# A change to a kernel

A Trainium2 kernel in raw Bass. Each change is traced through the code before it is run; then its result is given, and at the end why.

## The inputs

From the reference program:

~~~python
kernel_name = 'mk_cond_seq_d2_seqx_r4_e687b3'
~~~

The reference program's inputs, by name, type and shape:

~~~text
x: float32 [8, 512, 256]
cond_1024: float32 [8, 256]
L0_cond_Wqkv: float32 [256, 768]
L0_cond_Wproj: float32 [256, 256]
L0_cond_bproj: float32 [256]
L0_cond_W1: float32 [256, 1024]
L0_cond_b1: float32 [1024]
L0_cond_W2: float32 [1024, 256]
L0_cond_b2: float32 [256]
L0_cond_g1: float32 [256]
L0_cond_be1: float32 [256]
L0_cond_g2: float32 [256]
L0_cond_be2: float32 [256]
L0_cond_Wada: float32 [256, 1536]
L0_cond_bada: float32 [1536]
L1_cond_ln_g: float32 [256]
L1_cond_ln_b: float32 [256]
L1_cond_Wg: float32 [256, 256]
L1_cond_bg: float32 [256]
L1_cond_Wb: float32 [256, 256]
L1_cond_bb: float32 [256]
L1_cond_Wqkv: float32 [768, 256]
L1_cond_bqkv: float32 [768]
L1_cond_Wp: float32 [256, 256]
L1_cond_bp: float32 [256]
L1_cond_W1: float32 [1024, 256]
L1_cond_b1: float32 [1024]
L1_cond_W2: float32 [256, 1024]
L1_cond_b2: float32 [256]
~~~

## The kernel

This version passes the check below. Parts that the changes do not touch are left out, as marked.

~~~python
from contextlib import ExitStack
import concourse.bass as bass
import numpy as np
from concourse import mybir
F32 = mybir.dt.float32
BF16 = mybir.dt.bfloat16
ALU = mybir.AluOpType
ACT = mybir.ActivationFunctionType
AX = mybir.AxisListType
P = 128
B, T, D = 8, 512, 256
H = 16
HD = D // H
F = 4 * D
EPS = 1e-5
TT = T // P
KT = D // P
FT = F // P
GROUPS = H // 4
CUTS = 6
CUT_ROWS = CUTS * HD
ALL_ROWS = CUT_ROWS + 3
Q_PARTS = (0, 0, 0, 1, 1, 2)
K_PARTS = (0, 1, 2, 0, 1, 0)
VW = HD + 1
VROW = H * VW + 16
STEPS = GROUPS * TT
# ... lines 28 to 50 stand in the diff
        "scale0": {"scale": 1}, "scale1": {"scale": 1},
        "keep0": {"keep": 1, "x_in": 1}, "close1": {"close": 1}, "stat_a": {},
        "stackq0": {}, "stackq1": {}, "stackk0": {"stack0": 1}, "stackk1": {"stack1": 1}}
# ... lines 54 to 65 stand in the diff
        self.eng, self.i, self.passed, self.registers = eng, i, passed, {}
    def apart(self):
        self.eng.sem_inc(self.passed, 1)
    def value(self, per, fixed):
        if per not in self.registers:
            pair = self.eng.alloc_register(f"grown_{per}"), self.eng.alloc_register(f"value_{per}")
            self.registers[per] = pair
            self.apart()
            self.eng.reg_mul(pair[0], self.i, per)
        grown, value = self.registers[per]
# ... lines 76 to 79 left out
class Count:
    def __init__(self):
        self.n, self.start, self.loop, self.per = 0, 0, None, 0
    def enter(self, loop, first, per):
        self.start, self.n, self.loop, self.first, self.per = self.n, 0, loop, first, per
    def leave(self, passes):
        assert self.n == self.per, (self.n, self.per)
        self.n, self.loop = self.start + passes * self.per, None
    def at(self, times=1, add=0):
        if self.loop is None:
            return self.n * times + add
        fixed = (self.start - self.first * self.per + self.n) * times + add
        return self.loop, self.per * times, fixed
    def index(self):
# ... lines 94 to 103 stand in the diff
FIRST_FULL, LAST_FULL = 3, B - 2
def wait(eng, sem, value, apart=False):
    if isinstance(value, int):
        if value > 0:
            eng.wait_ge(sem, value)
        return
    loop, per, fixed = value
    assert FIRST_FULL * per + fixed > 0, (per, fixed)
    eng.wait_ge(sem, loop.value(per, fixed))
    if apart:
        loop.apart()
def run_passes(eng, work, passed):
    at = {name: Count() for name in COUNTS}
    at["x_in"].n = 1
    for chunk in FIRST:
        do_chunk(at, work, chunk, 0)
    for i in range(FIRST_FULL):
        one_pass(at, work, i, i)
    with eng.Fori(FIRST_FULL, LAST_FULL + 1) as i:
# ... lines 123 to 125 left out
        one_pass(at, work, i, None)
    for name in COUNTS:
        at[name].leave(LAST_FULL + 1 - FIRST_FULL)
    for i in range(LAST_FULL + 1, B + 2):
        one_pass(at, work, i, i)
    return at
def do_chunk(at, work, chunk, b):
    work(at, "chunk", chunk, b)
    for name, n in ADDS[chunk].items():
        at[name].n += n
# ... lines 136 to 163 stand in the diff
    with ctx:
        def sb(name, shape, dt=F32):
            return ctx.enter_context(nc.sbuf_tensor(name, shape, dt))
        def pb(name, shape, dt=F32):
            return ctx.enter_context(nc.psum_tensor(name, shape, dt))
        def sem(name):
            return ctx.enter_context(nc.semaphore(name))
        WQKV = [sb("WQKV0", [P, KT, 3 * D]), sb("WQKV1", [P, KT, 3 * D])]
        WP = [sb("WP0", [P, KT, D]), sb("WP1", [P, KT, D])]
        W1 = sb("W1", [P, KT, F])
        W2 = sb("W2", [P, FT, D])
        B1 = sb("B1", [P, FT])
# ... lines 176 to 178 left out
        QS = [sb("QS0", [P, H, T], BF16), sb("QS1", [P, H, T], BF16)]
        KS = [sb("KS0", [P, H, T], BF16), sb("KS1", [P, H, T], BF16)]
        V = [sb("V0", [P, TT, VROW]), sb("V1", [P, TT, VROW])]
        E = sb("E", [P, 2, 4, T])
        HID = sb("HID", [P, FT, T])
        OE = sb("OE", [P, GROUPS, T])
        OC = sb("OC", [P, KT, T])
        RB = sb("RB", [P, KT, T])
        RS = sb("RS", [P, T // 8])
        RR = sb("RR", [P, T // 8])
# ... lines 189 to 195 left out
        XT = sb("XT", [P, KT, T])
        X32 = sb("X32", [P, 2, T])
        PART = sb("PART", [P, 2, 3, 2, T], BF16)
        ROW0 = sb("ROW0", [P, 4, D])
        ROW1 = sb("ROW1", [P, 2, D])
        NT = sb("NT", [3 * H, T], BF16)
        MX = sb("MX", [P, TT, H])
        MR = sb("MR", [P, TT, H])
        NMP = sb("NMP", [P, TT, 3, H], BF16)
# ... lines 205 to 209 left out
        FM = sb("FM", [P, len(BY_FEATURE) * KT, B])
        ID32 = sb("ID32", [P, P])
        ID16 = sb("ID16", [P, P], BF16)
        CAUSAL = sb("CAUSAL", [P, P], BF16)
        CAUSAL_T = sb("CAUSAL_T", [P, P], BF16)
        CT = sb("CT", [P, KT, B])
        CE = sb("CE", [P, KT, B])
        CS = sb("CS", [P, KT, B])
        WADA = HID[:, 0:6, :].rearrange("p a b -> p (a b)").rearrange("p (k n) -> p k n", k=KT)
        WGB = E[:, 0, 0:2, :]
        MODS = OE[0:B, 0:3, :].rearrange("p a b -> p (a b)")
        GB = OE[0:B, 3, :]
        ROWS = QS[0].bitcast(F32)[0:B, 0:10, :]
        VEC = QS[1].bitcast(F32)[0:B, :, :].rearrange("p a b -> p (a b)")
        SC = [pb(f"SC{i}", [P, T]) for i in range(3)]
        DN = [pb(f"DN{i}", [P, T]) for i in range(2)]
        SX = [pb(f"SX{i}", [P, T]) for i in range(2)]
        OP = pb("OP", [P, T])
        sums_dram = nc.dram_tensor("recip_sums", (4, GROUPS, T), F32, kind="Internal").ap()
        rows_dram = nc.dram_tensor("row_vectors", (B, 6, D), F32, kind="Internal").ap()
# ... lines 230 to 237 left out
        dense_full = sem("dense_full")
        dense_done = sem("dense_done")
        head_full = sem("head_full")
        exp_done = sem("exp_done")
        scan_full = sem("scan_full")
        scan_done = sem("scan_done")
# ... lines 244 to 247 left out
        norm_dve = sem("norm_dve")
        high_dve = sem("high_dve")
        cut_pool = sem("cut_pool")
        max_pool = sem("max_pool")
        max_dma = [sem("max_dma0"), sem("max_dma1")]
        stack_dma = [sem("stack_dma0"), sem("stack_dma1")]
# ... lines 254 to 266 left out
        passed = {name: sem(f"passed_{name}") for name in ("sp", "pool", "act", "dve", "pe")}
        block = ctx.enter_context(nc.Block())
        @block.sync
        def _(sp):
# ... lines 271 to 282 left out
            sp.dma_start(W1[:], w1.rearrange("(k p) n -> p k n", p=P)).then_inc(other_load, 16)
            sp.dma_start(W2[:], w2.rearrange("(k p) n -> p k n", p=P)).then_inc(other_load, 16)
            sp.dma_start(WQKV[1][:], wqkv1.rearrange("(k p) n -> p k n", p=P)).then_inc(other_load, 16)
            sp.dma_start(WP[1][:], wp1.rearrange("(k p) n -> p k n", p=P)).then_inc(other_load, 16)
            with nc.allow_non_contiguous_dma(reason="small bias vectors by feature"):
                sp.dma_start(B1[:], b1.rearrange("(k p) -> p k", p=P)).then_inc(other_load, 16)
# ... lines 289 to 294 left out
            def work(at, kind, what, b):
                if kind != "chunk":
                    return
                if what in ("pack0", "pack1"):
                    wait(sp, out_done, at["group"].at(), apart=True)
                    wait(sp, dense_full, at["dense"].at(), apart=True)
# ... lines 301 to 305 left out
                elif what in ("recip0", "recip1"):
# ... lines 307 to 312 left out
                    for j in range(4):
                        sp.dma_start(RB[64 * (j % 2):64 * (j % 2) + 64, j // 2, :],
                                     sums_dram[j].unsqueeze(0).to_broadcast([HD, GROUPS, T]))\
                            .then_inc(spread_dma, 16)
                    if what == "recip0":
                        wait(sp, bias_pool, at["bias"].at(), apart=True)
                        wait(sp, res_dve, at["res"].at(), apart=True)
                        sp.dma_start(ROW0[:], rows_dram[bass.ds(b, 1), 0:4, :].to_broadcast([P, 4, D]))\
                            .then_inc(row0_dma, 16)
                    else:
                        wait(sp, close_pool, at["close"].at(3), apart=True)
                        sp.dma_start(ROW1[:], rows_dram[bass.ds(b, 1), 4:6, :].to_broadcast([P, 2, D]))\
                            .then_inc(row1_dma, 16)
                elif what == "keep0":
                    wait(sp, keep_dve, at["keep"].at(1, 1), apart=True)
                    if not isinstance(b, int) or b + 1 < B:
                        sp.dma_start(XIN[:], x[bass.ds(b + 1, 1)].rearrange("a (t p) d -> p (a t) d", p=P))\
                            .then_inc(x_dma, 16)
                elif what == "close1":
                    wait(sp, close_pool, at["close"].at(3, 3), apart=True)
                    sp.dma_start(out[bass.ds(b, 1)].rearrange("a (t p) d -> p (a t) d", p=P), OUT[:])\
# ... lines 334 to 341 stand in the diff
                        sp.dma_start((QS, KS)[side][n][HD * r:HD * r + HD, :, :],
                                     PART[:, side, (Q_PARTS, K_PARTS)[side][r], :, :])\
                            .then_inc(stack_dma[n], 16)
            run_passes(sp, work, passed["sp"])
            sp.wait_ge(store_dma, 16 * B)
        @block.gpsimd
        def _(pool):
            g = nc.gpsimd
            g.memset(ID32[:], 0.0).then_inc(consts, 1)
            g.memset(ID16[:], 0.0).then_inc(consts, 1)
            g.memset(CAUSAL[:], 0.0).then_inc(consts, 1)
            g.memset(CAUSAL_T[:], 0.0).then_inc(consts, 1)
            pool.wait_ge(consts, 4)
            for m in (ID32, ID16):
                g.affine_select(out=m[:], in_=m[:], compare_op=ALU.not_equal, fill=1.0, base=0,
                                pattern=[[-1, P]], channel_multiplier=1).then_inc(consts, 1)
            g.affine_select(out=CAUSAL[:], in_=CAUSAL[:], compare_op=ALU.is_ge, fill=MASKED, base=0,
                            pattern=[[-1, P]], channel_multiplier=1).then_inc(consts, 1)
            g.affine_select(out=CAUSAL_T[:], in_=CAUSAL_T[:], compare_op=ALU.is_ge, fill=MASKED, base=0,
                            pattern=[[1, P]], channel_multiplier=-1).then_inc(consts, 1)
            g.memset(HALF[:], -0.5).then_inc(consts, 1)
            g.memset(V[0][:], 1.0).then_inc(consts, 1)
            g.memset(V[1][:], float(D) ** 0.5).then_inc(consts, 1)
            pool.wait_ge(consts, N_CONSTS - 2)
            g.memset(KS[0][CUT_ROWS:ALL_ROWS, :, :], 1.0).then_inc(consts, 1)
            pool.wait_ge(consts, N_CONSTS - 1)
            g.memset(KS[1][CUT_ROWS:ALL_ROWS, :, :], 1.0).then_inc(consts, 1)
            pool.wait_ge(consts, N_CONSTS)
# ... lines 370 to 395 stand in the diff
                    g.tensor_scalar(NMP[:, :, 0, :], MX[:], 1.0, 0.0, ALU.mult, ALU.add).then_inc(max_pool, 1)
                    wait(pool, max_pool, m.at(4, 1), apart=True)
                    g.tensor_tensor(MR[:], MX[:], NMP[:, :, 0, :], ALU.subtract).then_inc(max_pool, 1)
                    wait(pool, max_pool, m.at(4, 2), apart=True)
                    g.tensor_scalar(NMP[:, :, 1, :], MR[:], 1.0, 0.0, ALU.mult, ALU.add).then_inc(max_pool, 1)
                    wait(pool, max_pool, m.at(4, 3), apart=True)
                    g.tensor_tensor(NMP[:, :, 2, :], MR[:], NMP[:, :, 1, :], ALU.subtract).then_inc(max_pool, 1)
                elif what == "recip0":
                    wait(pool, row0_dma, at["rows0"].at(16, 16), apart=True)
                    wait(pool, keep_dve, at["keep"].at(), apart=True)
                    g.tensor_tensor(XR[:], XR[:], ROW0[:, 1:2, :].to_broadcast([P, TT, D]), ALU.add)\
                        .then_inc(bias_pool, 1)
                elif what == "hold1":
                    wait(pool, res_dve, at["res"].at(), apart=True)
                    wait(pool, other_load, 16 * N_LOAD, apart=True)
                    wait(pool, dense_done, at["dense"].at(), apart=True)
                    g.tensor_tensor(RH[:], R1[:], BP1[:].unsqueeze(1).to_broadcast([P, TT, D]), ALU.add)\
                        .then_inc(hold_pool, 1)
                elif what == "close1":
                    c = at["close"]
                    wait(pool, norm_dve, at["norm"].at(4), apart=True)
                    wait(pool, row1_dma, at["rows1"].at(16), apart=True)
# ... lines 418 to 420 left out
                        .then_inc(close_pool, 1)
                    wait(pool, close_pool, c.at(3, 2), apart=True)
                    g.tensor_tensor(OUT[:], OUT[:], TMP[:], ALU.add).then_inc(close_pool, 1)
            run_passes(pool, work, passed["pool"])
        @block.scalar
        def _(act):
            a = nc.scalar
            act.wait_ge(first_load, 16 * N_FIRST_LOAD)
            a.activation(CE[:], CT[:], ACT.Exp, scale=-1.0).then_inc(set_act, 1)
# ... lines 430 to 439 stand in the diff
                            wait(act, pv_done, at["step"].at(1, -1))
                        wait(act, head_full, at["head"].at(1, j + 1))
                        a.activation(E[:, at["step"].index() % 2, j, lo:T], SC[(4 * s + j) % 3][:, lo:T],
                                     ACT.Exp, scale=HD ** -0.5 if attend == 0 else 1.0)\
                            .then_inc(exp_done, 1)
                    return
                if kind != "chunk":
                    return
                c = at["dense"]
                def bank(k):
                    wait(act, dense_full, c.at(1, k + 1))
                    return DN[(c.index() + k) % 2]
                if what in ("turn_a", "turn_m", "turn_1"):
                    first = {"turn_a": 0, "turn_m": 2, "turn_1": 4}[what]
                    for ft in range(KT):
                        a.activation(XT[:, ft, :], bank(ft)[:], ACT.Identity,
                                     scale=FM[:, first * KT + ft, bass.ds(b, 1)],
                                     bias=FM[:, (first + 1) * KT + ft, bass.ds(b, 1)])\
# ... lines 458 to 465 stand in the diff
                        else:
# ... lines 467 to 477 stand in the diff
                    wait(act, max_dma[0], at["max0"].at(16))
                    wait(act, max_dma[1], at["max1"].at(16))
                    a.activation(NT[:], psum.bitcast(BF16)[0:3 * H, 0:T], ACT.Copy).then_inc(dense_done, 1)
                    wait(act, dense_done, c.at(1, 1))
                    act.dma_start(QS[n][CUT_ROWS:ALL_ROWS, :, :], NT[:]).then_inc(max_dma[n], 16)
            run_passes(act, work, passed["act"])
        @block.vector
        def _(dve):
            v = nc.vector
            done = [0]
            def then(ins):
                done[0] += 1
                ins.then_inc(set_dve, 1)
# ... lines 491 to 497 left out
            assert n == SILU_READY
            dve.wait_ge(first_load, 16 * N_FIRST_LOAD)
            for c in range(3):
                dve.wait_ge(set_pe, c + 1)
                then(v.tensor_tensor(MODS[:, c * T:c * T + T], SC[c][0:B, :], VEC[:, c * T:c * T + T], ALU.add))
# ... lines 503 to 521 left out
            n = then(v.scalar_tensor_tensor(ROWS[:, SHIFT_M, :], scale_m, 1.0, be2, ALU.add, ALU.mult))
            dve.wait_ge(set_dve, n)
            for row, plus in ((SHIFT1, beta), (SHIFT_A, shift_a), (SHIFT_M, shift_m)):
                n = then(v.tensor_tensor(ROWS[:, row, :], ROWS[:, row, :], plus, ALU.add))
            assert n == ROWS_READY
            dve.wait_ge(set_pe, 5)
            n = then(v.tensor_copy(FM[:], SX[0][:, 0:len(BY_FEATURE) * KT * B]
                                   .rearrange("p (k b) -> p k b", b=B)))
            assert n == FM_READY
# ... lines 531 to 542 stand in the diff
                v.tensor_copy(OE[:, g, :], OP[:]).then_inc(out_done, 1)
            def stats(at, src):
                c = at["norm"]
                for t in range(TT):
                    v.bn_stats(STAT[:, t, :], src[:, t, :]).then_inc(stat_dve, 1)
                wait(dve, stat_dve, c.at(9, 4), apart=True)
                for t in range(TT):
                    v.bn_aggr(MV[:, t, :], STAT[:, t, :]).then_inc(stat_dve, 1)
# ... lines 551 to 572 stand in the diff
                    return
                c = at["dense"]
                def bank(k):
                    wait(dve, dense_full, c.at(1, k + 1))
                    return DN[(c.index() + k) % 2]
                if what == "stat_a":
                    wait(dve, x_dma, at["x_in"].at(16))
                    stats(at, XIN)
                elif what in ("norm_a", "norm_m", "norm_1", "norm_o"):
                    src = {"norm_a": XIN, "norm_m": XR, "norm_1": R1, "norm_o": TMP}[what]
                    dst = OUT if what == "norm_o" else XN
                    wait(dve, rstd_pool, at["norm"].at(1, 1))
                    if what == "norm_o":
                        wait(dve, store_dma, at["close"].at(16))
                    else:
                        wait(dve, dense_full, c.at())
                    for t in range(TT):
                        v.tensor_scalar(dst[:, t, :], src[:, t, :], MV[:, t, 0:1], RSTD[:, t:t + 1],
                                        ALU.subtract, ALU.mult).then_inc(norm_dve, 1)
                elif what in ("q0", "k0", "q1", "k1"):
                    side = "qk".index(what[0])
# ... lines 594 to 600 stand in the diff
                        psum = bank(tp)[:].rearrange("p (t h d) -> p t h d", t=2, d=HD)
                        for t in range(2):
                            dst = V[n][:, 2 * tp + t, 0:H * VW].rearrange("p (h e) -> p h e", e=VW)[:, :, 0:HD]
                            if n == 0:
                                ins = v.tensor_copy(dst, psum[:, t])
                            else:
# ... lines 607 to 621 stand in the diff
                                        ROW0[:, gate:gate + 1, :].to_broadcast([P, 2, D]), ALU.mult)\
                            .then_inc(dense_done, 1)
# ... lines 624 to 630 stand in the diff
                    wait(dve, hold_pool, at["hold"].at())
                    for tp in range(2):
                        v.tensor_tensor(TMP[:, 2 * tp:2 * tp + 2, :], bank(tp)[:].rearrange("p (t d) -> p t d", d=D),
                                        RH[:, 2 * tp:2 * tp + 2, :], ALU.add).then_inc(dense_done, 1)
                    wait(dve, dense_done, c.at(1, 2))
                    stats(at, TMP)
                elif what in ("recip0", "recip1"):
                    wait(dve, compact_dma, at["pack"].at(80))
                    wait(dve, recip_dma, at["sums"].at(16))
                    v.reciprocal(RR[:], RS[:]).then_inc(recip_dve, 1)
                elif what in ("scale0", "scale1"):
                    wait(dve, spread_dma, at["sums"].at(64))
                    v.tensor_tensor(OC[:], OC[:], RB[:], ALU.mult).then_inc(scaled_dve, 1)
                elif what == "keep0":
                    wait(dve, x_dma, at["x_in"].at(16))
                    v.tensor_copy(XR[:], XIN[:]).then_inc(keep_dve, 1)
            run_passes(dve, work, passed["dve"])
        @block.tensor
        def _(pe):
            t_ = nc.tensor
            pe.wait_ge(first_load, 16 * N_FIRST_LOAD)
            pe.wait_ge(set_dve, SILU_READY)
            for c in range(3):
                for k in range(KT):
                    ins = t_.matmul(SC[c][0:B, :], CS[:, k, :], WADA[:, k, c * T:c * T + T],
                                    start=k == 0, stop=k == KT - 1)
                ins.then_inc(set_pe, 1)
            for k in range(KT):
                ins = t_.matmul(OP[0:B, :], CT[:, k, :], WGB[:, k, :], start=k == 0, stop=k == KT - 1)
            ins.then_inc(set_pe, 1)
            pe.wait_ge(consts, N_CONSTS)
            pe.wait_ge(set_dve, ROWS_READY)
            for n, row in enumerate(BY_FEATURE):
                for ft in range(KT):
                    c = (n * KT + ft) * B
                    ins = t_.transpose(SX[0][:, c:c + B], ROWS[:, row, ft * P:ft * P + P], ID32[0:B, 0:B])
            ins.then_inc(set_pe, 1)
            pe.wait_ge(set_dve, FM_READY)
            pe.wait_ge(other_load, 16 * N_LOAD)
            marks = {}
            def pv(at, attend, s):
                g, kt = s // TT, s % TT
                lo = P * kt if attend == 0 else 0
                wait(pe, exp_done, at["head"].at())
                if s == 0:
                    wait(pe, dense_done, at["dense"].at())
                if kt == 0:
                    wait(pe, out_done, at["group"].at())
                for j in range(4):
                    h = 4 * g + j
                    ins = t_.matmul(OP[32 * j:32 * j + 32, lo:T], V[attend][:, kt, h * VW:h * VW + 32],
                                    E[:, (at["step"].index() - 1) % 2, j, lo:T],
                                    start=kt == 0, stop=kt == TT - 1)
                ins.then_inc(pv_done, 1)
            def score_t(at, attend, s, j):
                g, kt = s // TT, s % TT
                h = 4 * g + j
                lo = P * kt if attend == 0 else 0
                u = 4 * s + j
                wait(pe, exp_done, at["head"].at(1, j if u == 0 else j - 2))
                ins = t_.matmul(SC[u % 3][:, lo:T], KS[attend][0:ALL_ROWS, h, kt * P:kt * P + P],
                                QS[attend][0:ALL_ROWS, h, lo:T], start=True, stop=attend == 1)
# ... lines 693 to 730 stand in the diff
                    return
                c = at["dense"]
                def bank(k):
                    wait(pe, dense_done, c.at(1, k - 1))
# ... lines 735 to 750 stand in the diff
                elif what in ("q0", "k0", "q1", "k1"):
                    side, n = "qk".index(what[0]), int(what[1])
                    wait(pe, dense_done, marks["xt"])
                    for t in range(2):
                        psum = bank(t)
                        for kt in range(KT):
                            lo = (2 * side + t) * P
                            ins = t_.matmul(psum[:], WQKV[n][:, kt, lo:lo + P], XT[:, kt, :],
                                            start=kt == 0, stop=kt == KT - 1)
                        ins.then_inc(dense_full, 1)
                elif what in ("v0", "v1"):
                    n = int(what[-1])
                    for tp in range(2):
                        by_token(tp, XT, lambda kt: WQKV[n][:, kt, 2 * D:3 * D], (2 * tp, 2 * tp + 1), KT)
                elif what in ("proj0", "proj1"):
                    n = int(what[-1])
# ... lines 767 to 786 stand in the diff
                    for qt in range(TT):
                        ins = t_.transpose(psum[0:3 * H, qt * P:qt * P + P],
                                           NMP[:, qt, :, :].rearrange("p a h -> p (a h)"), ID16[:])
                    ins.then_inc(dense_full, 1)
            run_passes(pe, work, passed["pe"])
SILU_READY, ROWS_READY, FM_READY = 3, 20, 21
N_FIRST_LOAD, N_LOAD = 16, 8
N_CONSTS = 13
_SHAPE = (B, T, D)
def kernel(**inputs):
    import concourse.bacc as bacc
    from concourse.bass_utils import run_bass_kernel_spmd
    a = {k: np.asarray(v) for k, v in inputs.items()}
    def qk_order(w):
        return w.reshape(-1, H // 2, 2, HD).transpose(0, 2, 3, 1).reshape(-1, D)
# ... lines 802 to 804 left out
    w1 = a["L1_cond_Wqkv"].reshape(H, HD, 3, D).transpose(2, 3, 0, 1).reshape(3, D, D)
    bq1 = a["L1_cond_bqkv"].reshape(H, HD, 3).transpose(2, 0, 1).reshape(3, D)
    arrays = {
        "x": a["x"],
        "cond_t": a["cond_1024"].T,
# ... lines 810 to 815 left out
        "wp1": out_order(a["L1_cond_Wp"].T),
        "wgb1": np.concatenate([a["L1_cond_Wg"].T, a["L1_cond_Wb"].T], axis=1),
# ... lines 818 to 825 left out
    arrays = {f"in_{k}": np.ascontiguousarray(v) for k, v in arrays.items()}
    nc = bacc.Bacc("TRN2", target_bir_lowering=False, num_devices=1, dynamic_dma_scratch_size=1024)
    args = {k: nc.dram_tensor(k, v.shape, mybir.dt.from_np(v.dtype), kind="ExternalInput").ap()
            for k, v in arrays.items()}
    names = list(args)
    out = nc.dram_tensor("out", _SHAPE, F32, kind="ExternalOutput").ap()
# ... lines 832 to 834 left out
~~~

## The check

Each version is built for the chip and then run in the instruction-level simulator with its race detector on. The run must end, and the outputs must be finite and agree with the reference within bounds. A version can fail by a data race, a semaphore race, a deadlock, NaN or inf, wrong values, a read of memory that it has not written, or a refusal by the build. The simulator fills memory that was never written with NaN and refuses most reads of bytes that still belong to an earlier tile. The race detector takes semaphore waits and drains, with what follows from them, as order. Queue order serves between TensorE's matmuls and transposes, except in the row-tile case below; on another engine it does not order a compute instruction's write after an earlier compute instruction's read, whatever the distance. It also counts as data races, when nothing orders them, two engines on one PSUM bank and 32-partition quadrant, reads included; two matmuls from different row tiles of one tiling mode into one bank and quadrant; and two Pool instructions in which different Q7 cores both read or both write the same 16 partitions, the cores being counted from each operand's start partition. A wait on an engine's compute instruction covers its earlier compute instructions. Most reads of SBUF or PSUM bytes last written under another tensor's name are refused, padding included.

## Change 1, to the kernel above

~~~diff
--- before.py
+++ after.py
@@ -28,23 +28,23 @@
 MASKED = -3.0e38
 GATE_A, GATE_A_BIAS, GATE_M, GATE_M_BIAS, NORM1, SHIFT1, NORM_A, SHIFT_A, NORM_M, SHIFT_M = range(10)
 BY_FEATURE = (NORM_A, SHIFT_A, NORM_M, SHIFT_M, NORM1, SHIFT1)
-SLOT_X = {0: ("recip0",), 1: ("stackk0", "v0"), 2: ("hold1",), 3: ("scale0",), 4: ("proj0",),
-          5: ("norm_m", "turn_m"), 6: ("up_a",), 8: ("up_b",), 9: ("down_a",), 11: ("down_b", "keep0"),
-          12: ("norm_1", "turn_1"), 14: ("q1",), 15: ("max0",)}
-AFTER_X = ("pack1", "stackq1", "k1")
-SLOT_Y = {0: ("stat_a", "recip1"), 1: ("stackk1", "v1", "norm_a"), 2: ("turn_a",), 3: ("scale1",),
-          4: ("proj1",), 6: ("norm_o", "close1"), 9: ("q0",), 15: ("max1",)}
-AFTER_Y = ("pack0", "stackq0", "k0")
-BEHIND = {"recip0": 1, "hold1": 2, "scale0": 1, "proj0": 1, "norm_m": 1, "turn_m": 1, "up_a": 1,
-          "up_b": 1, "down_a": 1, "down_b": 1, "keep0": 0, "norm_1": 1, "turn_1": 1, "q1": 1, "k1": 1,
-          "v1": 1, "stackq1": 1, "stackk1": 1, "max0": 0, "pack1": 2, "recip1": 2, "scale1": 2,
-          "proj1": 2, "norm_o": 2, "close1": 2, "stat_a": -1, "norm_a": -1, "turn_a": -1, "q0": -1,
-          "k0": -1, "stackq0": -1, "stackk0": 0, "v0": 0, "pack0": 0, "max1": 1}
-SCAN_X = [()] * 3 + [(0,), (1, 2), (3,), (4,), (5, 6), (7,), (8, 9), (10,), (11, 12), (13,), (14, 15)] + [()] * 2
-SCAN_Y = [()] * 3 + [(0,), (1, 2), (3,), (4, 5), (6,), (7, 8), (9,), (10, 11), (12,), (13,), (14,), (15,), ()]
-FIRST = ("stat_a", "norm_a", "turn_a", "q0", "stackq0", "k0")
-ADDS = {"proj0": {"dense": 2, "res": 2}, "proj1": {"dense": 2}, "down_a": {"dense": 1, "res": 1},
-        "down_b": {"dense": 1, "res": 1}, "up_a": {"dense": 4}, "up_b": {"dense": 4},
+SLOT_X = """
+    A recip0 A stackk0 A hold1 A A A scale0 proj0 norm_m A A turn_m s s up_0 s up_1 s up_2 s up_3 s
+    A s up_4 s up_5 s up_6 s up_7 s A s down_0 s s down_1 s A s s down_2 s s down_3 keep0 norm_1
+    s A s s A s s turn_1 s s s s s s s s nm0 A q1 A max0 k1 A last stackq1 stackk1 pack1 v1 stat_a
+    norm_a""".split()
+SLOT_Y = """
+    A turn_a A recip1 A q0 A s A s s scale1 A s s A proj1 s norm_o close1 s s s A s s s A s s s A s s s
+    A k0 s s s A s s s A s s s A s s s A s s nm1 A max1 last pack0 stackq0 v0""".split()
+BEHIND = {"recip0": 1, "hold1": 2, "scale0": 1, "proj0": 1, "norm_m": 1, "turn_m": 1, "keep0": 0,
+          "norm_1": 1, "turn_1": 1, "q1": 1, "k1": 1, "v1": 1, "stackq1": 1, "stackk1": 1,
+          "nm0": 0, "max0": 0, "pack1": 2, "recip1": 2, "scale1": 2, "proj1": 2, "norm_o": 2,
+          "close1": 2, "stat_a": -1, "norm_a": -1, "turn_a": -1, "q0": -1, "k0": -1, "stackq0": -1,
+          "stackk0": 0, "v0": -1, "pack0": 0, "nm1": 1, "max1": 1,
+          **{f"up_{n}": 1 for n in range(FT)}, **{f"down_{n}": 1 for n in range(TT)}}
+FIRST = ("stat_a", "norm_a", "turn_a", "q0", "k0", "stackq0", "v0")
+ADDS = {"proj0": {"dense": 2, "res": 2}, "proj1": {"dense": 2}, "down_0": {}, "down_2": {},
+        "down_1": {"dense": 1, "res": 1}, "down_3": {"dense": 1, "res": 1}, "nm0": {}, "nm1": {},
         "max0": {"dense": 1, "maxima": 1, "max0": 1}, "max1": {"dense": 1, "maxima": 1, "max1": 1},
         "hold1": {"hold": 1}, "recip0": {"sums": 1, "rows0": 1, "bias": 1},
         "recip1": {"sums": 1, "rows1": 1}, "pack0": {"pack": 1}, "pack1": {"pack": 1},
@@ -54,12 +54,14 @@
 for _n in ("turn_m", "turn_1", "turn_a", "v0", "v1"):
     ADDS[_n] = {"dense": 2}
 for _n in ("q0", "k0", "q1", "k1"):
-    ADDS[_n] = {"dense": 2, "cut": 1}
+    ADDS[_n] = {"dense": 2, "high": 4, "low": 0} if _n == "k1" else {"dense": 2, "high": 1, "low": 3}
+for _n in range(FT):
+    ADDS[f"up_{_n}"] = {"dense": 1}
 for _n in ("norm_m", "norm_1", "norm_a", "norm_o"):
     ADDS[_n] = {"norm": 1}
 ADDS["norm_m"]["bias"] = 1
 COUNTS = ("dense", "res", "bias", "maxima", "max0", "max1", "hold", "pack", "sums", "scale", "rows0",
-          "rows1", "keep", "x_in", "close", "stack0", "stack1", "cut", "norm", "head", "step", "group",
+          "rows1", "keep", "x_in", "close", "stack0", "stack1", "high", "low", "norm", "head", "step", "group",
           "scan")
 class Loop:
     def __init__(self, eng, i, passed):
@@ -94,10 +96,11 @@
         return self.n if self.loop is None else self.start + self.n
 def per_pass():
     per = dict.fromkeys(COUNTS, 0)
-    for slot in (*SLOT_X.values(), AFTER_X, *SLOT_Y.values(), AFTER_Y):
-        for chunk in slot:
-            for name, n in ADDS[chunk].items():
-                per[name] += n
+    for chunk in SLOT_X + SLOT_Y:
+        for name, n in ADDS.get(chunk, {}).items():
+            per[name] += n
+    for slot in (SLOT_X, SLOT_Y):
+        assert slot.count("A") == STEPS and slot.count("s") == H * TT // 2, (slot.count("A"), slot.count("s"))
     per.update(head=2 * 4 * STEPS, step=2 * STEPS, group=2 * GROUPS, scan=2 * H * TT)
     return per
 PER = per_pass()
@@ -136,28 +139,28 @@
 def one_pass(at, work, i, number):
     def live(behind):
         return number is None or 0 <= number - behind < B
-    for slot, after, attend, scan, heads in (
-        (SLOT_X, AFTER_X, 1, 0, SCAN_X),
-        (SLOT_Y, AFTER_Y, 0, 1, SCAN_Y),
-    ):
-        attending = live(2 if attend else 0)
-        scanning = live(1 if scan else 0)
-        for s in range(STEPS):
-            work(at, "step", (s, attend if attending else None, scan, heads[s] if scanning else ()), i)
-            if attending:
-                at["head"].n += 4
-                at["step"].n += 1
-                at["group"].n += s > 0 and s % TT == 0
-            at["scan"].n += TT * len(heads[s]) if scanning else 0
-            for chunk in slot.get(s, ()):
-                if live(BEHIND[chunk]):
-                    do_chunk(at, work, chunk, i - BEHIND[chunk])
-        if attending:
-            work(at, "last", attend, i)
-            at["group"].n += 1
-        for chunk in after:
-            if live(BEHIND[chunk]):
-                do_chunk(at, work, chunk, i - BEHIND[chunk])
+    for slot, attend, layer in ((SLOT_X, 1, 0), (SLOT_Y, 0, 1)):
+        attending, scanning = live(2 if attend else 0), live(1 if layer else 0)
+        step = half = 0
+        for what in slot:
+            if what == "A":
+                if attending:
+                    work(at, "attend", (step, attend), i)
+                    at["head"].n += 4
+                    at["step"].n += 1
+                    at["group"].n += step > 0 and step % TT == 0
+                    step += 1
+            elif what == "s":
+                if scanning:
+                    work(at, "scan", (layer, half // 2, 2 * (half % 2)), i)
+                    at["scan"].n += 2
+                    half += 1
+            elif what == "last":
+                if attending:
+                    work(at, "last", attend, i)
+                    at["group"].n += 1
+            elif live(BEHIND[what]):
+                do_chunk(at, work, what, i - BEHIND[what])
 def two_layers(nc, x, cond_t, wqkv0, wproj0, w1, w2, wada, wqkv1, wp1, wgb1, b1, b_qk1, bv1, bp1,
                vectors, out):
     ctx = ExitStack()
@@ -334,8 +337,8 @@
                         .then_inc(store_dma, 16)
                 elif what in ("stackq0", "stackq1", "stackk0", "stackk1"):
                     n, side = int(what[-1]), "qk".index(what[5])
-                    wait(sp, high_dve, at["cut"].at(), apart=True)
-                    wait(sp, cut_pool, at["cut"].at(3), apart=True)
+                    wait(sp, high_dve, at["high"].at(), apart=True)
+                    wait(sp, cut_pool, at["low"].at(), apart=True)
                     if side == 0:
                         wait(sp, pv_done, at["step"].at(), apart=True)
                     for r in range(CUTS):
@@ -370,26 +373,26 @@
             def work(at, kind, what, b):
                 if kind != "chunk":
                     return
-                if what in ("stat_a", "proj0", "down_b", "proj1"):
+                if what in ("stat_a", "proj0", "down_3", "proj1"):
                     wait(pool, stat_dve, at["norm"].at(9, 9), apart=True)
                     g.tensor_tensor(RSTD[:], VE[:], HALF[:], ALU.pow).then_inc(rstd_pool, 1)
                 elif what == "norm_m":
                     wait(pool, norm_dve, at["norm"].at(4, 4), apart=True)
                     g.tensor_tensor(XR[:], XR[:], ROW0[:, 3:4, :].to_broadcast([P, TT, D]), ALU.add)\
                         .then_inc(bias_pool, 1)
-                elif what in ("q0", "k0", "q1", "k1"):
+                elif what in ("q0", "k0", "q1"):
                     side = "qk".index(what[0])
                     part = PART[:, side, :, :, :]
-                    c = at["cut"]
-                    wait(pool, high_dve, c.at(1, 1), apart=True)
+                    c = at["low"]
+                    wait(pool, high_dve, at["high"].at(1, 1), apart=True)
                     wait(pool, stack_dma[0], at["stack0"].at(192), apart=True)
                     wait(pool, stack_dma[1], at["stack1"].at(192), apart=True)
                     g.tensor_tensor(X32[:], X32[:], part[:, 0], ALU.subtract).then_inc(cut_pool, 1)
-                    wait(pool, cut_pool, c.at(3, 1), apart=True)
+                    wait(pool, cut_pool, c.at(1, 1), apart=True)
                     g.tensor_scalar(part[:, 1], X32[:], 1.0, 0.0, ALU.mult, ALU.add).then_inc(cut_pool, 1)
-                    wait(pool, cut_pool, c.at(3, 2), apart=True)
+                    wait(pool, cut_pool, c.at(1, 2), apart=True)
                     g.tensor_tensor(part[:, 2], X32[:], part[:, 1], ALU.subtract).then_inc(cut_pool, 1)
-                elif what in ("max0", "max1"):
+                elif what in ("nm0", "nm1"):
                     m = at["maxima"]
                     wait(pool, scan_done, at["scan"].at(), apart=True)
                     wait(pool, dense_full, at["dense"].at(), apart=True)
@@ -430,10 +433,8 @@
             act.wait_ge(other_load, 16 * N_LOAD)
             act.wait_ge(set_dve, FM_READY)
             def work(at, kind, what, b):
-                if kind == "step":
-                    s, attend, _, _ = what
-                    if attend is None:
-                        return
+                if kind == "attend":
+                    s, attend = what
                     lo = P * (s % TT) if attend == 0 else 0
                     for j in range(4):
                         if j == 0:
@@ -458,8 +459,8 @@
                             .then_inc(dense_done, 1)
                 elif what in ("q0", "k0", "q1", "k1"):
                     side = "qk".index(what[0])
-                    wait(act, cut_pool, at["cut"].at(3))
-                    wait(act, high_dve, at["cut"].at())
+                    wait(act, cut_pool, at["low"].at())
+                    wait(act, high_dve, at["high"].at())
                     for t in range(2):
                         if what[1] == "0":
                             ins = a.activation(X32[:, t, :], bank(t)[:], ACT.Copy)
@@ -467,11 +468,10 @@
                             ins = a.activation(X32[:, t, :], bank(t)[:], ACT.Identity,
                                                bias=BQK1[:, 2 * side + t:2 * side + t + 1])
                         ins.then_inc(dense_done, 1)
-                elif what in ("up_a", "up_b"):
-                    for k in range(4):
-                        ht = k + 4 * (what == "up_b")
-                        a.activation(HID[:, ht, :], bank(k)[:], ACT.Gelu, bias=B1[:, ht:ht + 1])\
-                            .then_inc(dense_done, 1)
+                elif what.startswith("up_"):
+                    ht = int(what[-1])
+                    a.activation(HID[:, ht, :], bank(0)[:], ACT.Gelu, bias=B1[:, ht:ht + 1])\
+                        .then_inc(dense_done, 1)
                 elif what in ("max0", "max1"):
                     n = int(what[-1])
                     psum = bank(0)
@@ -531,12 +531,14 @@
             dve.wait_ge(set_dve, n)
             dve.wait_ge(consts, N_CONSTS)
             dve.wait_ge(other_load, 16 * N_LOAD)
-            def scan(at, k, scan_head, qt):
-                wait(dve, scan_full, at["scan"].at(1, k + 1))
-                w = (qt + 1) * P if scan_head[0] == 0 else T
-                v.reduce_max(MX[:, qt, scan_head[1]:scan_head[1] + 1],
-                             SX[(at["scan"].index() + k) % 2][:, 0:w], AX.X, negate=True)\
-                    .then_inc(scan_done, 1)
+            def scan(at, layer, h, qt):
+                if h == 0 and qt == 0:
+                    wait(dve, max_pool, at["maxima"].at(4))
+                for k in range(2):
+                    wait(dve, scan_full, at["scan"].at(1, k + 1))
+                    w = (qt + k + 1) * P if layer == 0 else T
+                    v.reduce_max(MX[:, qt + k, h:h + 1], SX[k][:, 0:w], AX.X, negate=True)\
+                        .then_inc(scan_done, 1)
             def take_out(at, g):
                 wait(dve, pv_done, at["step"].at())
                 wait(dve, compact_dma, at["pack"].at(80))
@@ -551,22 +553,13 @@
                 wait(dve, stat_dve, c.at(9, 8), apart=True)
                 v.tensor_scalar(VE[:], MV[:, :, 1], 1.0, EPS, ALU.mult, ALU.add).then_inc(stat_dve, 1)
             def work(at, kind, what, b):
-                if kind == "step":
-                    s, attend, layer, heads = what
-                    if heads and heads[0] == 0:
-                        wait(dve, max_pool, at["maxima"].at(4))
-                    out_now = attend is not None and s > 0 and s % TT == 0
-                    if heads:
-                        scan(at, 0, (layer, heads[0]), 0)
-                        scan(at, 1, (layer, heads[0]), 1)
-                    if out_now:
+                if kind == "scan":
+                    scan(at, *what)
+                    return
+                if kind == "attend":
+                    s = what[0]
+                    if s > 0 and s % TT == 0:
                         take_out(at, s // TT - 1)
-                    if heads:
-                        scan(at, 2, (layer, heads[0]), 2)
-                        scan(at, 3, (layer, heads[0]), 3)
-                    for n, h in enumerate(heads[1:]):
-                        for qt in range(TT):
-                            scan(at, TT * (n + 1) + qt, (layer, h), qt)
                     return
                 if kind == "last":
                     take_out(at, GROUPS - 1)
@@ -594,7 +587,16 @@
                     wait(dve, dense_done, c.at(1, 2))
                     wait(dve, stack_dma[0], at["stack0"].at(192))
                     wait(dve, stack_dma[1], at["stack1"].at(192))
-                    v.tensor_copy(PART[:, side, 0, :, :], X32[:]).then_inc(high_dve, 1)
+                    c = at["high"]
+                    part = PART[:, side, :, :, :]
+                    v.tensor_copy(part[:, 0], X32[:]).then_inc(high_dve, 1)
+                    if what == "k1":
+                        wait(dve, high_dve, c.at(1, 1))
+                        v.tensor_tensor(X32[:], X32[:], part[:, 0], ALU.subtract).then_inc(high_dve, 1)
+                        wait(dve, high_dve, c.at(1, 2))
+                        v.tensor_copy(part[:, 1], X32[:]).then_inc(high_dve, 1)
+                        wait(dve, high_dve, c.at(1, 3))
+                        v.tensor_tensor(part[:, 2], X32[:], part[:, 1], ALU.subtract).then_inc(high_dve, 1)
                 elif what in ("v0", "v1"):
                     n = int(what[-1])
                     for tp in range(2):
@@ -607,15 +609,15 @@
                                 ins = v.tensor_tensor(dst, psum[:, t],
                                                       BV1[:].rearrange("p (h d) -> p h d", d=HD), ALU.add)
                         ins.then_inc(dense_done, 1)
-                elif what in ("proj0", "down_a", "down_b"):
+                elif what in ("proj0", "down_1", "down_3"):
                     wait(dve, row0_dma, at["rows0"].at(16))
                     wait(dve, bias_pool, at["bias"].at())
                     if what == "proj0":
                         wait(dve, close_pool, at["close"].at(3))
-                    if what == "down_a":
+                    if what == "down_1":
                         wait(dve, hold_pool, at["hold"].at())
                     gate, dst = (0, XR) if what == "proj0" else (2, R1)
-                    pairs = (0, 1) if what == "proj0" else ("ab".index(what[-1]),)
+                    pairs = (0, 1) if what == "proj0" else (int(what[-1]) // 2,)
                     for n, tp in enumerate(pairs):
                         two = slice(2 * tp, 2 * tp + 2)
                         v.tensor_tensor(TMP[:, two, :], bank(n)[:].rearrange("p (t d) -> p t d", d=D),
@@ -624,7 +626,7 @@
                         wait(dve, dense_done, c.at(1, n + 1))
                         v.tensor_tensor(dst[:, two, :], XR[:, two, :], TMP[:, two, :], ALU.add)\
                             .then_inc(res_dve, 1)
-                    if what != "down_a":
+                    if what != "down_1":
                         wait(dve, res_dve, at["res"].at(1, len(pairs)))
                         stats(at, dst)
                 elif what == "proj1":
@@ -693,38 +695,32 @@
                 if attend == 0:
                     ins = t_.matmul(SC[u % 3][:, lo:lo + P], ID16[:], CAUSAL_T[:], start=False, stop=True)
                 ins.then_inc(head_full, 1)
-            def score(at, k, layer, h, qt):
-                bank = SX[(at["scan"].index() + k) % 2]
-                wait(pe, scan_done, at["scan"].at(1, k - 1))
-                w = (qt + 1) * P if layer == 0 else T
-                ins = t_.matmul(bank[:, 0:w], QS[layer][0:CUT_ROWS, h, qt * P:qt * P + P],
-                                KS[layer][0:CUT_ROWS, h, 0:w], start=True, stop=layer == 1)
-                if layer == 0:
-                    ins = t_.matmul(bank[:, qt * P:w], ID16[:], CAUSAL[:], start=False, stop=True)
-                ins.then_inc(scan_full, 1)
+            def scan(at, layer, h, qt):
+                if h == 0 and qt == 0:
+                    wait(pe, stack_dma[layer], at[f"stack{layer}"].at(192))
+                for k in range(2):
+                    q = qt + k
+                    bank = SX[k]
+                    wait(pe, scan_done, at["scan"].at(1, k - 1))
+                    w = (q + 1) * P if layer == 0 else T
+                    ins = t_.matmul(bank[:, 0:w], QS[layer][0:CUT_ROWS, h, q * P:q * P + P],
+                                    KS[layer][0:CUT_ROWS, h, 0:w], start=True, stop=layer == 1)
+                    if layer == 0:
+                        ins = t_.matmul(bank[:, q * P:w], ID16[:], CAUSAL[:], start=False, stop=True)
+                    ins.then_inc(scan_full, 1)
             def work(at, kind, what, b):
-                if kind == "step":
-                    s, attend, layer, heads = what
-                    if s == 0 and attend is not None:
+                if kind == "scan":
+                    scan(at, *what)
+                    return
+                if kind == "attend":
+                    s, attend = what
+                    if s == 0:
                         wait(pe, max_dma[attend], at[f"max{attend}"].at(16))
-                    if heads and heads[0] == 0:
-                        wait(pe, stack_dma[layer], at[f"stack{layer}"].at(192))
-                    if attend is not None:
-                        for j in range(3):
-                            score_t(at, attend, s, j)
-                    if heads:
-                        score(at, 0, layer, heads[0], 0)
-                        score(at, 1, layer, heads[0], 1)
-                    if attend is not None:
-                        if s > 0:
-                            pv(at, attend, s - 1)
-                        score_t(at, attend, s, 3)
-                    if heads:
-                        score(at, 2, layer, heads[0], 2)
-                        score(at, 3, layer, heads[0], 3)
-                    for n, h in enumerate(heads[1:]):
-                        for qt in range(TT):
-                            score(at, TT * (n + 1) + qt, layer, h, qt)
+                    for j in range(3):
+                        score_t(at, attend, s, j)
+                    if s > 0:
+                        pv(at, attend, s - 1)
+                    score_t(at, attend, s, 3)
                     return
                 if kind == "last":
                     pv(at, what, STEPS - 1)
@@ -735,16 +731,18 @@
                     return DN[(c.index() + k) % 2]
                 def by_token(k, rows, weights, tiles, depth):
                     psum = bank(k)
-                    for n, t in enumerate(tiles):
+                    for t in tiles:
                         for kt in range(depth):
-                            ins = t_.matmul(psum[:, n * D:n * D + D], rows[:, kt, t * P:t * P + P],
+                            ins = t_.matmul(psum[:, t % 2 * D:t % 2 * D + D], rows[:, kt, t * P:t * P + P],
                                             weights(kt), start=kt == 0, stop=kt == depth - 1)
-                    ins.then_inc(dense_full, 1)
+                    if t % 2:
+                        ins.then_inc(dense_full, 1)
                 if what in ("turn_a", "turn_m", "turn_1"):
-                    wait(pe, norm_dve, at["norm"].at(4))
                     for ft in range(KT):
                         psum = bank(ft)
                         for t in range(TT):
+                            if ft == 0:
+                                wait(pe, norm_dve, at["norm"].at(4, t - 3))
                             ins = t_.transpose(psum[:, t * P:t * P + P], XN[:, t, ft * P:ft * P + P], ID32[:])
                         ins.then_inc(dense_full, 1)
                     marks["xt"] = c.at(1, 2)
@@ -767,20 +765,18 @@
                     wait(pe, scaled_dve, at["scale"].at())
                     for tp in range(2):
                         by_token(tp, OC, lambda kt: WP[n][:, kt, :], (2 * tp, 2 * tp + 1), KT)
-                elif what in ("up_a", "up_b"):
+                elif what.startswith("up_"):
+                    ht = int(what[-1])
                     wait(pe, dense_done, marks["xt"])
-                    for k in range(4):
-                        ht = k + 4 * (what == "up_b")
-                        psum = bank(k)
-                        for kt in range(KT):
-                            ins = t_.matmul(psum[:], W1[:, kt, ht * P:ht * P + P], XT[:, kt, :],
-                                            start=kt == 0, stop=kt == KT - 1)
-                        ins.then_inc(dense_full, 1)
-                    marks["hid"] = c.at(1, 4)
-                elif what in ("down_a", "down_b"):
-                    tp = "ab".index(what[-1])
+                    psum = bank(0)
+                    for kt in range(KT):
+                        ins = t_.matmul(psum[:], W1[:, kt, ht * P:ht * P + P], XT[:, kt, :],
+                                        start=kt == 0, stop=kt == KT - 1)
+                    ins.then_inc(dense_full, 1)
+                    marks["hid"] = c.at(1, 1)
+                elif what.startswith("down_"):
                     wait(pe, dense_done, marks["hid"])
-                    by_token(0, HID, lambda ht: W2[:, ht, :], (2 * tp, 2 * tp + 1), FT)
+                    by_token(0, HID, lambda ht: W2[:, ht, :], (int(what[-1]),), FT)
                 elif what in ("max0", "max1"):
                     psum = bank(0).bitcast(BF16)
                     wait(pe, max_pool, at["maxima"].at(4, 4), apart=True)
~~~

### Trace

1. The hunks in order.
- The schedule: SLOT_X and SLOT_Y become flat lists of "A", "s", "last" and chunks. max splits into nm (Pool) and max (PE, ACT); up splits into 8, down into 4.
- FIRST gains v0 and puts k0 before stackq0.
- ADDS and COUNTS: "cut" becomes "high" and "low".
- per_pass and one_pass walk the lists. There are new kinds "attend" and "scan".
- SP: stack waits use high and low.
- Pool: down_3, the cuts for q0, k0 and q1 only, and nm0/nm1.
- ACT: attend, the waits before X32, and up_n with bank(0).
- DVE: scan in halves on SX[k], take_out, k1's whole cut, down_1/down_3.
- PE: scan, attend, by_token with `t % 2`, turn with per-tile norm waits, up_n, down_n.

2. Slot counts. The assert needs 16 "A" and 32 "s" per list. SLOT_X "A": line 1 has A recip0 A stackk0 A hold1 A A A (6), then A A after norm_m (8); line 2 has one (9) and one after up_7 s (10), one after down_1 (11); line 3 "s A s s A" (13), after nm0 (14), after q1 (15), after max0 k1 (16). "s": line 1 "s s", then after up_0, up_1, up_2, up_3: 6. Line 2: s after A (7), after up_4..up_7 (11), after A (12), after down_0 two (14), down_1 (15), after A two (17), after down_2 two (19). Line 3: s (20), s s (22), s s (24), and eight after turn_1 (32). Both agree.

3. SLOT_Y "A": before turn_a, before recip1, before q0, after q0, then after s: A turn_a, A recip1, A q0, A s, A s s scale1, that is 5; "A s s" 6; "A proj1" 7; "s s s A" 8; three more "s s s A" to the line's end give 9 and 10, with "s s s" closing the line. Line 2: A k0 11, then A 12, 13, 14, 15 ("A k0 s s s A s s s A s s s A s s s A s s nm1 A"), and the one after nm1 is 16. "s": after A 1, two 3, two 5, after proj1 6, three 9, three 12, three 15, three 18; line 2: 3, 3, 3, 3, 2 = 14, total 32. The assert holds.

4. Register counts. dense per pass: proj 4, down 2, up 8, max 2, turns 6, v 4, q/k 8 = 34, even. bank(k) uses `c.index() + k` with index from `self.start + self.n`, so parity repeats in the loop. The scan total per pass is 128, with SX[k] by k = 0, 1 and an even start, so it alternates as before; `scan_done` at(1, k-1) frees the bank used two earlier. DVE reduces each in the same order.

5. down: down_0 adds 0, down_1 adds 1. by_token(0, HID, ..., (0,), 8) writes columns 0:256 of bank(0), and down_1 columns 256:512 of the same bank since the count has not moved. Does start=True on the second half clear the first half's bits? The first group is finished, and the Trainium skill's PSUM page says only bits are cleared, not data. Between down_0 and down_1 stand "s s" on SX only, no dense chunk. Between down_2 and down_3: "s s" likewise. down_0's bank wait is dense_done at -1, met. The increment comes once at t=1 and t=3. For proj and v, tiles (0,1): the increment after the loop with t=1; one each. ADDS match. DVE down_1 pair index `1 // 2` = 0, down_3 gives 1.

6. HID: up_n waits xt and bank; ACT up_n writes HID[ht]. WAR against the previous down's reads of HID: ACT waits dense_full c.at(1,1), a later PE matmul's increment, which covers earlier PE work. marks["hid"] is c.at(1,1) at up_7, n before it plus 1, equal to all eight. In down, marks is fixed at that value. Is marks set before the dynamic loop valid within it? up_7 runs earlier in the same pass, X slot. marks["xt"] for q1: turn_1 precedes in X. For q0/k0/v0: turn_a in Y; k0 and v0 come later in Y, with no other turn in Y. v1 comes after turn_1 in X, before turn_a. For up: turn_m in X. XT survives: v0 in Y reads XT from turn_a, and the next turn_m follows. ACT's turn_m write waits dense_full of turn_m, after v0 on PE. Sound.

7. XN: norm_a is now the last chunk in X, turn_a after the first A of Y. norm_a waits dense_full c.at(), so turn_1 transposes are done. Turn: `wait(pe, norm_dve, at["norm"].at(4, t - 3))` for t = 0..3 gives 4n-3..4n; norm increments once per tile in order. stat_a comes before norm_a directly: MV and RSTD. stat_a writes STAT/MV; the prior user norm_1 reads MV on DVE, and stats for norm_o come at proj1. RSTD from Pool at stat_dve 9n+9: Pool's write of RSTD against norm_1's read, ordered through DVE stat_dve's later increments. Norm_a reads XIN; keep0 copies XIN earlier with behind 0, and stat_a behind -1 loads b+1 by keep0's DMA. In X order keep0 then stat_a, same pass. x_in at(16) counts: the first pass begins with x_in 1, keep0 adds 1. Good.

8. VE: stats write VE while Pool's pow reads the previous one; norm waits rstd_pool(at+1) between, and every stats is followed by its norm: proj0→norm_m, down_3→norm_1, stat_a→norm_a, proj1→norm_o. No interleave.

9. XR, ROW0: recip0 at Pool adds to XR; keep0 precedes it by a pass. recip0 loads ROW0 after res counts; down_3 last reads ROW0. ROW0 column 3 is read by norm_m's bias, covered by bias wait. keep0's write of XR after down_3: DVE's own reads of XR in down_3 close by the res wait before stats. hold1 reads R1 of the previous batch: live(2)... BEHIND hold1 = 1 with R1 written in down_3 behind 1, that comes later in X. So does hold1(b) run at pass b+1 in X before down_3(b)? In the passing code hold1 sat at slot 2 and down at 9 too, BEHIND 1, and proj1 is behind 2, so hold1 reads the R1 of batch i-2. At pass 1, hold1 is live (0) and reads R1 unwritten?

10. Count hold1 against lines: `"hold1": 1`, live at i = 1..8. At i=1, R1 has not been written by down_3, which runs later in pass 1. The reading is the same in the old code (`2: ("hold1",)`, BEHIND 1, before down_a at 9), and that code passes; a first write of R1 lies perhaps in left-out setup lines. The batches: hold1 at pass 2 stores batch 0's R1, used by proj1 in pass 2 Y (batch 0). At pass 9, hold1 is not live (9-1=8), yet proj1(7) needs batch 7's RH. In the old code this would give wrong values for batch 7, so the reading is suspect.

11. Correction: the diff shows BEHIND with "hold1": 2 in the old table and no hold1 entry in the new one. The new table lists recip0, scale0, proj0, norm_m, turn_m, keep0, norm_1, turn_1, q1, k1, v1, stackq1, stackk1, nm0, max0, pack1, recip1, scale1, proj1, norm_o, close1, stat_a, norm_a, turn_a, q0, k0, stackq0, stackk0, v0, pack0, nm1, max1, up_*, down_*.The last point misreads the diff: the added line is `BEHIND = {"recip0": 1, "hold1": 2, ...`, so hold1 is present with 2. It is first live at pass 2, after down_3(0), and at pass 9 serves batch 7. Steps 9 and 10 raise nothing.

12. K and V buffers. k0 now sits mid-Y while KS[0] is still attended. Can stackk0 overwrite KS[0]? On SP it follows stackq0, whose `wait(sp, pv_done, ...)` covers all Y steps. stackk1 follows stackq1 likewise. v0's copies into V[0] wait for v0's dense_full, later on PE than the last pv. PART: q0 waits stack1, q1 waits stack0. k1's DVE steps are chained by high 1, 2, 3, with per pass high 7 and low 9; the next X32 write waits for both. All close.

13. nm: `maxima` rises only at max, PE waits at(4, 4), and the next layer's first scan waits at(4) after max was counted. Closed.

14. dense_done is incremented by ACT and by DVE. Can a DVE increment stand in for an ACT one? Each ACT-to-DVE handover needs an order. q0 to proj1: DVE's own q0 chunk has `wait(dve, dense_done, c.at(1, 2))`. up_7 to down_1: PE waits marks["hid"]. k1 to v1, and k0 to v0 in FIRST: DVE's k chunk waits. Left over, where `max1` and `v0` are both live, is Y's tail: `max1 last pack0 stackq0 v0`.

15. Let c be the dense count before max1. PE does max1's transposes, dense_full c+1. ACT waits max_dma, copies to NT (dense_done c+1), waits `c.at(1, 1)` = c+1, then starts the DMA from NT. PE goes on: pv(15) waits exp_done of attend 15, which on ACT is before max1's copy. v0 tp 0 has count c+1, so bank(0) waits dense_done >= c, which does not need max1's copy. It fills the other DN bank, and DVE's v0 waits only dense_full c+2, then increments dense_done. take_out before it waits pv_done and compact_dma, neither from max1's copy.

16. Thus ACT's max1 increment and DVE's v0 increment are unordered. PE's bank(1) wait for c+1, before overwriting the bank ACT reads, and ACT's own wait for c+1 before the NT DMA, can each be met by either. Before the change, k0 followed max1, both on ACT, and v0 came after DVE's k0 wait. No printed line restores this; the v0 branches on PE and DVE are printed whole. It first arises at pass 1, where max1(0) and v0(2) are both live.

17. Weighing: counts, slots, bank parity and the down halves hold. The fault expected is the shared dense_done at max1 against v0: a wait that different increments can meet. Data races on DN or NT would follow from the same gap, but the semaphore race is the more direct report.

Verdict before the run: it fails with a semaphore race (chance of passing: 17 in 100).

### Result

The version failed with a semaphore race.

~~~text
SemaphoreRace: DVE (I-3662) increments semaphore 109:dense_done from 47 to 48 and is not ordered after Activation (I-1394)'s wait for it >= 47, which can be met by Activation (I-1392) (incremented it to 47) and also by this update: on hardware the wait may pass after either.
~~~

## Trying a fix

Steps 14 to 16 found this fault. ACT's copy of max1 raises dense_done to 47 and ACT waits for 47 before its NT DMA; DVE's v0 raises it to 48 unordered. DVE must wait for the count before v0; this also serves PE's bank(1) wait.

~~~diff
--- before.py
+++ after.py
@@ -600,4 +600,5 @@
                 elif what in ("v0", "v1"):
                     n = int(what[-1])
+                    wait(dve, dense_done, c.at())
                     for tp in range(2):
                         psum = bank(tp)[:].rearrange("p (t h d) -> p t h d", t=2, d=HD)
~~~

DVE's update to 48 now follows ACT's update to 47, so neither ACT's wait nor PE's bank(1) wait can be met in its place. ACT's max1 copy needs nothing from v0, so no cycle is expected. Most of the other handovers pass through norm_dve, out_done, scan_done or DVE's q and k waits. The remaining risk is a fault in later passes that the first report hid. Chance of passing: 85 in 100.

The patched version passed the check.

The run confirms that one DVE wait before `v0` removes the race and adds no deadlock; it was not run on a chip. It cures the fault. It gives up the overlap of ACT's `max1` copy with DVE's `v0` copies, while PE may still fill the first `v0` bank. For `v1` the wait adds nothing, since DVE's `k1` chunk has already waited for that count. The try's list of the other handovers leaves out `up_7` to `down_1`, which passes through PE's wait for `marks["hid"]`, as step 14 says.

## Why change 1 failed

The check's semaphore rule decides the case: an increment that a wait did not count, and by which it could also be met, is safe only if it is ordered after the wait or after the increments that the wait counted. Before the change `k0` followed `max1`, and DVE's `wait(dve, dense_done, c.at(1, 2))` there came before any later `v0`.

A chip could be harmed (not run). If DVE adds first, the count can be reached with ACT's copy unfinished. The DMA may then read stale `NT`, or PE's `bank(1)` may overwrite the bank ACT reads. The Trainium skill's PSUM page says that an increment attached to an engine instruction fires when that instruction completes, so DVE's says nothing of ACT's copy. It also says that two engines on one bank and quadrant at once raise a collision error.

The trace in hindsight. The verdict before the run was right and so was the cause. Steps 14 to 16 decided it, and step 16's pass 1 agrees with the message. False: step 9, "BEHIND hold1 = 1", step 10, `"hold1": 1`, and step 11, "no hold1 entry in the new one"; both tables print `"hold1": 2`. Step 11 itself corrects them. Step 10 also leaned on a guess about left-out setup lines. Step 3's "three more" before "9 and 10" should be two; its totals of 16 and 32 stand. The dense total of 34 and the `high` and `low` totals of 7 and 9 recount correctly. The DN and NT races named in step 17 come from the same gap, and the DVE wait closes it in the patched version.

To carry over. When two engines increment one counting semaphore, check for each wait that every increment it does not count is ordered after the wait, or after the increments that it counts. A wait on the later engine is one way to get that order, and a chain through other engines' waits also serves.
